# A change to a kernel

A Trainium2 kernel in raw Bass. Each change is traced through the code before it is run; then its result is given, and at the end why.

## The inputs

The reference program's inputs, by name, type and shape:

~~~text
x: float32 [8, 128, 512]
ctx_4096: float32 [8, 128, 512]
mask_BxSxS2_bk0: bool [8, 128, 128]
g_xattn: float32 [1]
g_ffn: float32 [1]
L0_xattn_position_bias: float32 [32, 128, 128]
L0_xattn_ln_weight: float32 [512]
L0_xattn_w_q: float32 [4096, 512]
L0_xattn_w_k: float32 [4096, 512]
L0_xattn_w_v: float32 [4096, 512]
L0_xattn_w_out: float32 [512, 4096]
L0_ffn_base_W: float32 [512, 512]
L0_ffn_base_b: float32 [512]
L0_ffn_router_W: float32 [15, 512]
L0_ffn_router_b: float32 [15]
L0_ffn_A: float32 [8, 16, 512]
L0_ffn_B: float32 [8, 512, 16]
L0_ffn_expert_map: int32 [15]
~~~

## The kernel

This version passes the check below. Parts that the changes do not touch are left out, as marked.

~~~python
from contextlib import ExitStack
import concourse.bass as bass
from concourse import mybir
F32 = mybir.dt.float32
F32R = mybir.dt.float32r
U8 = mybir.dt.uint8
I32 = mybir.dt.int32
ALU = mybir.AluOpType
ACT = mybir.ActivationFunctionType
AX = mybir.AxisListType
P = 128
B, S, D = 8, 128, 512
H, DH = 32, 128
DC = D // P
HALVES = 2
BH = B // HALVES
TH = BH * S
G = H // 2
UNITS = 4 * G
NR, E, R = 15, 8, 16
ER = E * R
RW = ER + 16
LN_EPS = 1e-5
RMS_EPS = 1e-5
LORA_SCALE = 2.0
MASKED = 2.0 ** 100
def build(nc, x, ctxT, mask, g_xattn, g_ffn, bias, lnw, wqk, wv, wo, baseT, base_b, loraR, router_b,
          lora_B, expert_map, out):
    with ExitStack() as ctx:
        def sb(name, shape, dt=F32):
            return ctx.enter_context(nc.sbuf_tensor(name, shape, dt))
        def psum(name, shape):
            return ctx.enter_context(nc.psum_tensor(name, shape, F32))
        def sem(name):
            return ctx.enter_context(nc.semaphore(name))
# ... lines 36 to 66 left out
        tgate = sb("tgate", [P, 2])
        half_neg = sb("half_neg", [P, BH])
        bn6 = sb("bn6", [P, 2, BH, 6])
        mv = sb("mv", [P, 2, BH, 2])
        rstd_in, rstd = sb("rstd_in", [P, 2, BH]), sb("rstd", [P, 2, BH])
        rms_in, rms_r = sb("rms_in", [P, 2, BH]), sb("rms_r", [P, 2, BH])
        negmean = sb("negmean", [P, 2, BH])
# ... lines 74 to 91 left out
        QP = psum("QP", [P, TH])
# ... lines 93 to 123 left out
        q_hi_done, k_hi_done, p_hi_done, a_hi_done = (sem(n) for n in (
            "q_hi_done", "k_hi_done", "p_hi_done", "a_hi_done"))
        q_lo_done, k_lo_done, p_lo_done, a_lo_done = (sem(n) for n in (
            "q_lo_done", "k_lo_done", "p_lo_done", "a_lo_done"))
        small_s_done, small_a_done, exp_done = sem("small_s_done"), sem("small_a_done"), sem("exp_done")
        bm_done, bms_done, a_rest_done = sem("bm_done"), sem("bms_done"), sem("a_rest_done")
# ... lines 130 to 133 left out
        f_w_hi, f_w_lo = sem("f_w_hi"), sem("f_w_lo")
        f_u, f_x1, f_bn, f_mv = sem("f_u"), sem("f_x1"), sem("f_bn"), sem("f_mv")
        f_stat, f_rstd, f_y = sem("f_stat"), sem("f_rstd"), sem("f_y")
        f_yt, f_yhi, f_ylo = sem("f_yt"), sem("f_yhi"), sem("f_ylo")
        f_rl, f_lg, f_chain, f_exp = sem("f_rl"), sem("f_lg"), sem("f_chain"), sem("f_exp")
# ... lines 139 to 141 left out
        def reached(eng, s, n):
            if not isinstance(n, int) or n > 0:
                eng.wait_ge(s, n)
        def f32(ap):
            return ap.bitcast(F32)
        def rows(half):
            return slice(half * TH, (half + 1) * TH)
        def tok(j):
            return slice(j * S, (j + 1) * S)
        def out_tiles_before(u, half, p):
            return 2 * (u - p) - 4
        w_base_hi = qk_hi.ap().rearrange("p a b c d -> p (a b c d)").rearrange("p (c n) -> p c n", c=DC)
        w_base_lo = qk_lo.ap().rearrange("p a b c d -> p (a b c d)").rearrange("p (c n) -> p c n", c=DC)
# ... lines 155 to 161 left out
        RL = [Vb.ap().rearrange("p a b -> p (a b)")[:, 0:2 * RW].rearrange("p (i n) -> p i n", i=2),
# ... lines 163 to 175 left out
        def _(sp):
# ... lines 177 to 182 left out
            sp.dma_start(qk_raw[:, 0, :, :, :], wqk[0, :, :, :, :]).then_inc(ld_qk[0], 16)
            sp.dma_start(row_bc[:, :], lnw.broadcast_to([P, D])).then_inc(ld_lnw, 16)
            sp.dma_start(qk_raw[:, 1, :, :, :], wqk[1, :, :, :, :]).then_inc(ld_qk[1], 16)
            sp.dma_start(bias_sb[:, 0, :], bias[0, :, :]).then_inc(ld_bias[0], 16)
            sp.dma_start(acc[:, BH:B, :], x[:, BH:B, :]).then_inc(ld_x[BH], 16)
            sp.wait_ge(c_lo_done, DC)
            sp.dma_start(stage[:, :, :], ctxT[:, :, rows(1)]).then_inc(ld_c[DC], 16)
            sp.dma_start(bias_sb[:, 1, :], bias[1, :, :]).then_inc(ld_bias[1], 16)
            sp.dma_start(o_raw[:, :, :], wo[0, :, :, :]).then_inc(ld_o, 16)
            sp.dma_start(gate[:, 0:1], g_xattn.broadcast_to([P, 1])).then_inc(ld_gate, 16)
            sp.dma_start(gate[:, 1:2], g_ffn.broadcast_to([P, 1])).then_inc(ld_gate, 16)
            sp.dma_start(rb_bc[:, :], router_b.broadcast_to([P, NR])).then_inc(ld_small, 16)
            sp.dma_start(emap[:, :], expert_map.broadcast_to([P, NR])).then_inc(ld_small, 16)
            def next_group(g):
                sp.wait_ge(qk_lo_done, 2 * g + 1)
                sp.dma_start(qk_raw[:, 0, :, :, :], wqk[2 * g + 2, :, :, :, :]).then_inc(ld_qk[0], 16)
                sp.wait_ge(wv_lo_done, g + 1)
                sp.dma_start(v_raw[:, :, :], wv[g + 1, :, :, :]).then_inc(ld_wv, 16)
                sp.wait_ge(qk_lo_done, 2 * g + 2)
                sp.dma_start(qk_raw[:, 1, :, :, :], wqk[2 * g + 3, :, :, :, :]).then_inc(ld_qk[1], 16)
                sp.wait_ge(bm_done, 4 * g + 3)
                sp.dma_start(bias_sb[:, 0, :], bias[2 * g + 2, :, :]).then_inc(ld_bias[0], 16)
                sp.wait_ge(bm_done, 4 * g + 4)
                sp.dma_start(bias_sb[:, 1, :], bias[2 * g + 3, :, :]).then_inc(ld_bias[1], 16)
                sp.wait_ge(wo_lo_done, g + 1)
                sp.dma_start(o_raw[:, :, :], wo[g + 1, :, :, :]).then_inc(ld_o, 16)
            next_group(0)
            sp.wait_ge(xn_done, B)
            sp.dma_start(row_bc[:, :], base_b.broadcast_to([P, D])).then_inc(ld_bb, 16)
            sp.wait_ge(c_lo_done, 2 * DC)
            sp.dma_start(stage[:, :, :], baseT).then_inc(ld_base, 16)
            with sp.Fori(1, G - 1) as g:
                next_group(g)
            sp.wait_ge(wv_lo_done, G)
            sp.dma_start(v_raw[:, :, 0:RW], loraR).then_inc(ld_lora, 16)
            sp.wait_ge(qk_lo_done, 2 * G)
            sp.dma_start(x_again, x[:, 0:BH, :]).then_inc(ld_x2[0], 16)
            sp.wait_ge(wo_lo_done, G)
            sp.dma_start(o_raw[:, 0, :], lora_B).then_inc(ld_loraB, 16)
            sp.wait_ge(f_u, BH)
            sp.dma_start(x_again, x[:, BH:B, :]).then_inc(ld_x2[1], 16)
            for j in range(B):
                sp.wait_ge(f_out, j + 1)
                sp.dma_start(out[:, j, :], out_ring[j % 2]).then_inc(stored[j % 2], 16)
            for done in stored:
                sp.wait_ge(done, 16 * (B // 2))
        @block.gpsimd
        def _(pool):
            pool.memset(ident[:, :], 0.0).then_inc(ident_zero, 1)
            pool.memset(half_neg[:, :], -0.5).then_inc(consts_done, 1)
            pool.iota(eidx[:, :], pattern=[[1, E]], base=0, channel_multiplier=0).then_inc(consts_done, 1)
            pool.wait_ge(ident_zero, 1)
            pool.affine_select(out=ident[:, :], in_=ident[:, :], compare_op=ALU.not_equal, fill=1.0,
                               base=0, pattern=[[-1, P]], channel_multiplier=1).then_inc(ident_done, 1)
            pool.wait_ge(consts_done, 2)
            def split_qk_lo(n, p):
                pool.wait_ge(qk_hi_done, n + 1)
                pool.tensor_tensor(qk_lo[:, p, :, :, :], qk_raw[:, p, :, :, :], f32(qk_hi[:, p, :, :, :]),
                                   ALU.subtract).then_inc(qk_lo_done, 1)
            def split_wv_lo(g):
                pool.wait_ge(wv_hi_done, g + 1)
                pool.tensor_tensor(v_lo[:, :, :], v_raw[:, :, :], f32(v_hi[:, :, :]),
                                   ALU.subtract).then_inc(wv_lo_done, 1)
            def root(h):
                pool.wait_ge(stats_done, 3 * h + 1)
                pool.tensor_tensor(rstd[:, h, :], rstd_in[:, h, :], half_neg[:, :], ALU.pow).then_inc(rstd_done, 1)
                pool.wait_ge(stats_done, 3 * h + 3)
                pool.tensor_tensor(rms_r[:, h, :], rms_in[:, h, :], half_neg[:, :], ALU.pow).then_inc(rms_done, 1)
            def bias_and_mask(g, s):
                t, p, half = 4 * g + s, s % 2, s // 2
                reached(pool, bms_done, t)
                if s < 2:
                    pool.wait_ge(ld_bias[p], 16 * (g + 1))
                if isinstance(g, int) and t == 0:
                    pool.wait_ge(mask_done, 1)
                one = bias_sb[:, p, :].rearrange("p (a k) -> p a k", a=1)
                pool.tensor_tensor(bm[:, :, :], maskneg[:, half * BH:(half + 1) * BH, :],
                                   one.broadcast_to([P, BH, S]), ALU.add).then_inc(bm_done, 1)
            def step(g, s):
                t, first = 4 * g + s, isinstance(g, int) and g == 0
                if not (first and t < 1):
                    reached(pool, s_done, t - 1)
                    pool.wait_ge(small_s_done, t)
                    pool.wait_ge(bm_done, t)
                    pool.tensor_tensor(bms[:, :, :], bm[:, :, :], small_s[:, :, :], ALU.add).then_inc(bms_done, 1)
                if not (first and t < 2):
                    a_remainder(t - 2, ((s - 2) % 4) // 2, s % 2)
                if s == 3 and not (isinstance(g, int) and g == G - 1):
                    split_qk_lo(2 * g + 2, 0)
                if s == 0 and not first:
                    split_qk_lo(2 * g + 1, 1)
                bias_and_mask(g, s)
                if s == 2 and not (isinstance(g, int) and g == G - 1):
                    split_wv_lo(g + 1)
            def a_remainder(u, half, p):
                reached(pool, a_lo_done, u)
                pool.wait_ge(small_a_done, u + 1)
                pool.wait_ge(a_hi_done, u + 1)
                pool.tensor_tensor(a_rest[:, :], small_a[:, :], f32(A_hi[:, half, p, :]),
                                   ALU.subtract).then_inc(a_rest_done, 1)
            def context_lo(c):
                pool.wait_ge(c_hi_done, DC + c + 1)
                pool.tensor_tensor(cT_lo[:, c, rows(1)], stage[:, c, :], f32(cT_hi[:, c, rows(1)]),
                                   ALU.subtract).then_inc(c_lo_done, 1)
            split_wv_lo(0)
            root(0)
            split_qk_lo(0, 0)
            split_qk_lo(1, 1)
            step(0, 0)
            context_lo(0)
            root(1)
            for c in range(1, DC):
                context_lo(c)
            for s in range(1, 4):
                step(0, s)
            with pool.Fori(1, G - 1) as g:
                for s in range(4):
                    step(g, s)
            for s in range(4):
                step(G - 1, s)
            def bms_last():
                reached(pool, s_done, UNITS - 1)
                pool.wait_ge(small_s_done, UNITS)
                pool.wait_ge(bm_done, UNITS)
                pool.tensor_tensor(bms[:, :, :], bm[:, :, :], small_s[:, :, :], ALU.add).then_inc(bms_done, 1)
            def late_low(n, dst, src, hi):
                pool.wait_ge(f_w_hi, n + 1)
                pool.tensor_tensor(dst, src, f32(hi), ALU.subtract).then_inc(f_w_lo, 1)
            def late_root(h):
                pool.wait_ge(f_stat, h + 1)
                pool.tensor_tensor(rstd[:, h, :], rstd_in[:, h, :], half_neg[:, :], ALU.pow).then_inc(f_rstd, 1)
            late_low(0, v_lo[:, :, 0:RW], v_raw[:, :, 0:RW], v_hi[:, :, 0:RW])
            late_low(1, w_base_lo[:, 0:2, :], stage[:, 0:2, :], w_base_hi[:, 0:2, :])
            late_root(0)
            bms_last()
            a_remainder(UNITS - 2, 1, 0)
            late_low(2, w_base_lo[:, 2:4, :], stage[:, 2:4, :], w_base_hi[:, 2:4, :])
            late_low(3, w_loraB_lo, o_raw[:, 0, :], w_loraB_hi)
            a_remainder(UNITS - 1, 1, 1)
            pool.wait_ge(f_tb, 1)
            for j in range(B):
                if j == 2:
                    late_root(1)
                pool.wait_ge(f_x1, j + 1)
                reached(pool, f_out, j - 1)
                if j < 2:
                    pool.wait_ge(exp_done, UNITS)
                    pool.wait_ge(bms_done, UNITS)
                pool.tensor_tensor(x1b[j % 2], acc[:, j, :], row_bc[:, :], ALU.add).then_inc(f_x1b, 1)
        @block.scalar
        def _(act):
            def high(dst, src, done):
                act.activation(dst, src, ACT.Copy).then_inc(done, 1)
            def context_hi(h, c):
                act.wait_ge(ld_c[c if h == 0 else DC], 16)
                high(cT_hi[:, c, rows(h)], stage[:, c, :], c_hi_done)
            def centred(j):
                h, i = j // BH, j % BH
                act.wait_ge(mean_done, h + 1)
                act.activation(acc[:, j, :], acc[:, j, :], ACT.Identity,
                               bias=negmean[:, h, i:i + 1]).then_inc(centred_done, 1)
            def hidden(j):
                h, i = j // BH, j % BH
                act.wait_ge(rstd_done, h + 1)
                act.wait_ge(xn_done, j + 1)
                act.activation(acc[:, j, :], acc[:, j, :], ACT.Identity,
                               scale=rstd[:, h, i:i + 1]).then_inc(hidden_done, 1)
            def x_hi(j):
                act.wait_ge(xt_psum, j + 1)
                high(xT_hi[:, :, tok(j)], xT_bank[j].rearrange("p (c n) -> p c n", c=DC), x_hi_done)
            def split_qk_hi(g, p):
                act.wait_ge(ld_qk[p], 16 * (g + 1))
                reached(act, k_done, 4 * g - 1 + p)
                high(qk_hi[:, p, :, :, :], qk_raw[:, p, :, :, :], qk_hi_done)
            def split_wv_hi(g):
                act.wait_ge(ld_wv, 16 * (g + 1))
                reached(act, v_done, 4 * g)
                high(v_hi[:, :, :], v_raw[:, :, :], wv_hi_done)
            def split_wo_hi(g):
                act.wait_ge(ld_o, 16 * (g + 1))
                reached(act, o_done, 8 * g)
                high(o_hi[:, :, :], o_raw[:, :, :], wo_hi_done)
            def small_scores(u):
                act.wait_ge(scores_done, u + 1)
                reached(act, bms_done, u)
                act.activation(small_s[:, :, :], Sb[:, :, 1, :], ACT.Copy).then_inc(small_s_done, 1)
            def attention_hi(u, half, p):
                act.wait_ge(pv_done, u + 1)
                reached(act, o_done, out_tiles_before(u, half, p))
                high(A_hi[:, half, p, :].rearrange("p (b q) -> p b q", b=BH), Ab[:, :, 0, :], a_hi_done)
                reached(act, a_rest_done, u)
                act.activation(small_a[:, :].rearrange("p (b q) -> p b q", b=BH), Ab[:, :, 1, :],
                               ACT.Copy).then_inc(small_a_done, 1)
            def exponentials(u):
                act.wait_ge(max_done, u + 1)
                reached(act, norm_done, u)
                for i in range(BH):
                    last = act.activation(p_exp[:, i, :], s_sb[:, i, :], ACT.Exp, bias=negmax[:, i:i + 1],
                                          accum_out=rowsum[:, i:i + 1])
                last.then_inc(exp_done, 1)
            def probs_hi(u):
                act.wait_ge(pt_done, u + 1)
                reached(act, pv_done, u)
                high(P_hl[:, :, 0, :], QP[:, :].rearrange("p (b q) -> p b q", b=BH), p_hi_done)
            def v_piece_hi(v, i):
                act.wait_ge(v_done, v + 1)
                if i == 0:
                    reached(act, pv_done, v - 2)
                if i == 2:
                    reached(act, pv_done, v - 2)
                bank = V_bank1 if isinstance(v, int) and v == 1 else Vb[:, :, :]
                high(V_hi[:, 2 * i:2 * i + 2, :], bank, v_hi_done)
            def q_hi(t):
                act.wait_ge(q_done, t + 1)
                reached(act, scores_done, t)
                high(Q_hi[:, :], QP[:, :], q_hi_done)
            def k_hi(t):
                act.wait_ge(k_done, t + 1)
                reached(act, scores_done, t)
                high(K_hl[:, :, 0, :], Kb[:, :].rearrange("p (b k) -> p b k", b=BH), k_hi_done)
            def step(g, s):
                t = 4 * g + s
                first, last = (isinstance(g, int) and g == n for n in (0, G - 1))
                small_scores(t - 1)
                if first and s == 1:
                    q_hi(t)
                    for j in range(BH, B):
                        x_hi(j)
                    exponentials(t - 1)
                else:
                    attention_hi(t - 2, ((s - 2) % 4) // 2, s % 2)
                    exponentials(t - 1)
                    q_hi(t)
                if last and s == 3:
                    feed_forward_hi(0)
                    feed_forward_hi(1)
                k_hi(t)
                if first and s < 3:
                    hidden(BH + 2 * s - 2)
                    hidden(BH + 2 * s - 1)
                if s == 3 and not last:
                    split_qk_hi(g + 1, 0)
                if s == 0:
                    split_qk_hi(g, 1)
                probs_hi(t - 1)
                if not (last and s == 3):
                    v_piece_hi(t + 1, (s + 1) % 4)
                if s == 2:
                    if not last:
                        split_wv_hi(g + 1)
                    split_wo_hi(g)
            def feed_forward_hi(n):
                if n == 0:
                    act.wait_ge(ld_lora, 16)
                    act.wait_ge(v_done, UNITS)
                    high(v_hi[:, :, 0:RW], v_raw[:, :, 0:RW], f_w_hi)
                elif n == 1:
                    act.wait_ge(ld_base, 16)
                    act.wait_ge(k_done, UNITS - 1)
                    high(w_base_hi[:, 0:2, :], stage[:, 0:2, :], f_w_hi)
                elif n == 2:
                    act.wait_ge(k_done, UNITS)
                    high(w_base_hi[:, 2:4, :], stage[:, 2:4, :], f_w_hi)
                else:
                    act.wait_ge(ld_loraB, 16)
                    act.wait_ge(pv_done, UNITS - 2)
                    high(w_loraB_hi, o_raw[:, 0, :], f_w_hi)
            split_wv_hi(0)
            for c in range(DC):
                context_hi(0, c)
            centred(0)
            split_qk_hi(0, 0)
# ... lines 455 to 473 left out
                step(0, s)
                if s == 1:
                    act.wait_ge(ld_gate, 32)
                    act.activation(tgate[:, :], gate[:, :], ACT.Tanh).then_inc(tanh_done, 1)
            with act.Fori(1, G - 1) as g:
                for s in range(4):
                    step(g, s)
            for s in range(4):
                step(G - 1, s)
            def y_hi(j):
                act.wait_ge(f_yt, j + 1)
                high(xT_hi[:, :, tok(j)], yT_bank[j % 2].rearrange("p (c n) -> p c n", c=DC), f_yhi)
            def route_exp(h):
                act.wait_ge(f_lg, h + 1)
                act.activation(le[:, :, :], lg[:, :, :], ACT.Exp).then_inc(f_exp, 1)
            def hw_hi(h):
                act.wait_ge(f_hwt, h + 1)
                reached(act, f_base, BH * h)
                high(hwT_hi[:, :], Kb[:, :], f_hwhi)
            small_scores(UNITS - 1)
            y_hi(0)
            y_hi(1)
            attention_hi(UNITS - 2, 1, 0)
            y_hi(2)
            exponentials(UNITS - 1)
            y_hi(3)
            feed_forward_hi(2)
            feed_forward_hi(3)
            probs_hi(UNITS - 1)
            route_exp(0)
            attention_hi(UNITS - 1, 1, 1)
            hw_hi(0)
            for j in range(BH, B):
                y_hi(j)
            route_exp(1)
            hw_hi(1)
        @block.vector
        def _(dve):
            def low(dst, src, hi, done):
                dve.tensor_tensor(dst, src, f32(hi), ALU.subtract).then_inc(done, 1)
            def context_lo(c):
                dve.wait_ge(c_hi_done, c + 1)
                low(cT_lo[:, c, rows(0)], stage[:, c, :], cT_hi[:, c, rows(0)], c_lo_done)
            def layernorm_stats(h):
                for i in range(BH):
                    dve.wait_ge(ld_x[i if h == 0 else BH], 16)
                    dve.bn_stats(bn6[:, h, i, :], acc[:, BH * h + i, :]).then_inc(bn_done, 1)
                for i in range(BH):
                    dve.wait_ge(bn_done, 2 * BH * h + i + 1)
                    dve.bn_aggr(mv[:, h, i, :], bn6[:, h, i, :]).then_inc(bn_done, 1)
                dve.wait_ge(bn_done, 2 * BH * (h + 1))
                dve.tensor_scalar(rstd_in[:, h, :], mv[:, h, :, 1], LN_EPS, None, ALU.add).then_inc(stats_done, 1)
                dve.tensor_scalar(negmean[:, h, :], mv[:, h, :, 0], -1.0, None, ALU.mult).then_inc(mean_done, 1)
            def rms_stats(h):
                dve.wait_ge(rstd_done, h + 1)
                dve.tensor_tensor(rms_in[:, h, :], mv[:, h, :, 1], rstd[:, h, :], ALU.mult).then_inc(ms_done, 1)
                dve.wait_ge(ms_done, h + 1)
                dve.tensor_tensor(rms_in[:, h, :], rms_in[:, h, :], rstd[:, h, :], ALU.mult).then_inc(stats_done, 1)
                dve.wait_ge(stats_done, 3 * h + 2)
                dve.tensor_scalar(rms_in[:, h, :], rms_in[:, h, :], RMS_EPS, None, ALU.add).then_inc(stats_done, 1)
            def norm_scales(h):
                dve.wait_ge(rms_done, h + 1)
                dve.tensor_tensor(norm_scale[:, h, :], rstd[:, h, :], rms_r[:, h, :], ALU.mult).then_inc(scale_done, 1)
            def normed(j):
                h, i = j // BH, j % BH
                if j == 0:
                    dve.wait_ge(ld_lnw, 16)
                if i == 0:
                    dve.wait_ge(scale_done, h + 1)
                dve.wait_ge(centred_done, j + 1)
                if j >= BH:
                    dve.wait_ge(xt_psum, j - BH + 1)
                dve.scalar_tensor_tensor(out=xn_at[j % BH], in0=acc[:, j, :], scalar=norm_scale[:, h, i:i + 1],
                                         in1=row_bc[:, :], op0=ALU.mult, op1=ALU.mult).then_inc(xn_done, 1)
            def x_lo(j):
                dve.wait_ge(x_hi_done, j + 1)
                low(xT_lo[:, :, tok(j)], xT_bank[j].rearrange("p (c n) -> p c n", c=DC),
                    xT_hi[:, :, tok(j)], x_lo_done)
            def mask_valid():
                dve.wait_ge(ld_mask, 16)
                dve.tensor_reduce(valid[:, :], mask8, AX.X, ALU.max).then_inc(valid_done, 1)
            def mask_negative():
                dve.tensor_scalar(maskneg[:, :, :], mask8, 1.0, MASKED, ALU.subtract, ALU.mult).then_inc(mask_done, 1)
            def scores(u):
                reached(dve, exp_done, u)
                dve.wait_ge(bms_done, u + 1)
                dve.tensor_tensor(s_sb[:, :, :], Sb[:, :, 0, :], bms[:, :, :], ALU.add).then_inc(s_done, 1)
                dve.wait_ge(s_done, u + 1)
                dve.tensor_reduce(negmax[:, :], s_sb[:, :, :], AX.X, ALU.max, negate=True).then_inc(max_done, 1)
            def attention_lo(u, half, p):
                dve.wait_ge(a_rest_done, u + 1)
                dve.tensor_tensor(A_lo[:, half, p, :].rearrange("p (b q) -> p b q", b=BH), Ab[:, :, 0, :],
                                  a_rest[:, :].rearrange("p (b q) -> p b q", b=BH), ALU.add).then_inc(a_lo_done, 1)
            def normalise(u, half):
                dve.wait_ge(exp_done, u + 1)
                dve.reciprocal(rinv[:, :], rowsum[:, :]).then_inc(rinv_done, 1)
                dve.wait_ge(rinv_done, u + 1)
                dve.tensor_tensor(rscale[:, :], rinv[:, :], valid[:, half * BH:(half + 1) * BH],
                                  ALU.mult).then_inc(rscale_done, 1)
                dve.wait_ge(rscale_done, u + 1)
                reached(dve, pt_done, u)
                scale = rscale[:, :].rearrange("p (b o) -> p b o", o=1).broadcast_to([P, BH, S])
                dve.tensor_tensor(p_norm[:, :, :], p_exp[:, :, :], scale, ALU.mult).then_inc(norm_done, 1)
            def probs_lo(u):
                dve.wait_ge(p_hi_done, u + 1)
                low(P_hl[:, :, 1, :], QP[:, :].rearrange("p (b q) -> p b q", b=BH), P_hl[:, :, 0, :], p_lo_done)
            def v_piece_lo(v, i):
                dve.wait_ge(v_hi_done, v + 1)
                bank = V_bank1 if isinstance(v, int) and v == 1 else Vb[:, :, :]
                low(V_lo[:, 2 * i:2 * i + 2, :], bank, V_hi[:, 2 * i:2 * i + 2, :], v_lo_done)
            def add_out(n, j):
                dve.wait_ge(o_done, n + 1)
                dve.tensor_tensor(acc[:, j, :], Ob[:, :], acc[:, j, :], ALU.add).then_inc(acc_done, 1)
            def q_lo(t):
                dve.wait_ge(q_hi_done, t + 1)
                low(Q_lo[:, :], QP[:, :], Q_hi[:, :], q_lo_done)
            def k_lo(t):
                dve.wait_ge(k_hi_done, t + 1)
                low(K_hl[:, :, 1, :], Kb[:, :].rearrange("p (b k) -> p b k", b=BH), K_hl[:, :, 0, :], k_lo_done)
            def split_wo_lo(g):
                dve.wait_ge(wo_hi_done, g + 1)
                low(o_lo[:, :, :], o_raw[:, :, :], o_hi[:, :, :], wo_lo_done)
            def step(g, s):
                t = 4 * g + s
                first, last = (isinstance(g, int) and g == n for n in (0, G - 1))
                if first and s == 3:
                    dve.wait_ge(hidden_done, B)
                if s == 3:
                    split_wo_lo(g)
                if first and s == 1:
                    x_lo(4)
                    dve.wait_ge(xt_psum, 7)
                scores(t - 1)
                if not (first and t < 2):
                    attention_lo(t - 2, ((s - 2) % 4) // 2, s % 2)
                if first and s == 1:
                    q_lo(t)
                    x_lo(5)
                    x_lo(6)
                    x_lo(7)
                normalise(t - 1, ((s - 1) % 4) // 2)
                if not (first and s == 1):
                    q_lo(t)
                if last and s == 3:
                    return
                k_lo(t)
                o, j = t - 3, 2 * ((s - 3) % 4)
                if not (first and t < 3):
                    add_out(2 * o, j)
                probs_lo(t - 1)
                v_piece_lo(t + 1, (s + 1) % 4)
                if not (first and t < 3):
                    add_out(2 * o + 1, j + 1)
            chained = [0]
            def tick(ins):
                chained[0] += 1
                ins.then_inc(f_chain, 1)
                dve.wait_ge(f_chain, chained[0])
            def x_plus_gated(j):
                dve.wait_ge(acc_done, 2 * UNITS - 2 * B + j + 1)
                if j % BH == 0:
                    dve.wait_ge(ld_x2[j // BH], 16)
                    dve.wait_ge(tanh_done, 1)
                dve.scalar_tensor_tensor(out=acc[:, j, :], in0=acc[:, j, :], scalar=tgate[:, 0:1],
                                         in1=x_again[:, j % BH, :], op0=ALU.mult, op1=ALU.add).then_inc(f_u, 1)
            def x1(j):
                n = 2 * UNITS - B + j
                dve.wait_ge(o_done, n + 1)
                dve.wait_ge(f_u, j + 1)
                dve.scalar_tensor_tensor(out=acc[:, j, :], in0=late_bank[n], scalar=tgate[:, 0:1],
                                         in1=acc[:, j, :], op0=ALU.mult, op1=ALU.add).then_inc(f_x1, 1)
            def x1_spread(j):
                dve.wait_ge(f_x1, j + 1)
                dve.bn_stats(bn6[:, j // BH, j % BH, :], acc[:, j, :]).then_inc(f_bn, 1)
            def x1_stats(j):
                dve.wait_ge(f_bn, j + 1)
                dve.bn_aggr(mv[:, j // BH, j % BH, :], bn6[:, j // BH, j % BH, :]).then_inc(f_mv, 1)
            def half_x1(h):
                for i in range(BH + 2):
                    if i < BH:
                        x1(BH * h + i)
                    if 0 < i <= BH:
                        x1_spread(BH * h + i - 1)
                    if i > 1:
                        x1_stats(BH * h + i - 2)
                ffn_rstd_in(h)
            def ffn_rstd_in(h):
                dve.wait_ge(f_mv, BH * (h + 1))
                dve.tensor_scalar(rstd_in[:, h, :], mv[:, h, :, 1], LN_EPS, None, ALU.add).then_inc(f_stat, 1)
            def y(j):
                h, i = j // BH, j % BH
                if i == 0:
                    dve.wait_ge(f_rstd, h + 1)
                if j == 0:
                    dve.wait_ge(f_w_lo, 1)
                reached(dve, f_yt, j - 1)
                dve.tensor_scalar(y_ring[j % 2], acc[:, j, :], mv[:, h, i, 0:1], rstd[:, h, i:i + 1],
                                  ALU.subtract, ALU.mult).then_inc(f_y, 1)
            def y_lo(j):
                dve.wait_ge(f_yhi, j + 1)
                low(xT_lo[:, :, tok(j)], yT_bank[j % 2].rearrange("p (c n) -> p c n", c=DC),
                    xT_hi[:, :, tok(j)], f_ylo)
            def router_constants():
                dve.wait_ge(ld_small, 32)
                dve.wait_ge(consts_done, 2)
                tick(dve.tensor_copy(emap_f[:, :], emap[:, :]))
                tick(dve.tensor_copy(eidx_f[:, :], eidx[:, :]))
                for e in range(E):
                    ins = dve.tensor_scalar(onehot[:, e, :], emap_f[:, :], eidx_f[:, e:e + 1], LORA_SCALE,
                                            ALU.is_equal, ALU.mult)
                tick(ins)
                dve.wait_ge(ld_bb, 16)
                dve.wait_ge(tanh_done, 1)
                dve.tensor_scalar(row_bc[:, :], row_bc[:, :], tgate[:, 1:2], None, ALU.mult).then_inc(f_tb, 1)
            def route(h):
                for k in range(2):
                    dve.wait_ge(f_rl, 2 * h + k + 1)
                    bc = rb_bc[:, :].rearrange("p (a n) -> p a n", a=1).broadcast_to([P, 2, NR])
                    tick(dve.tensor_tensor(lg[:, 2 * k:2 * k + 2, :], RL[k][:, :, ER:ER + NR], bc, ALU.add))
                tick(dve.tensor_reduce(lmax[:, :], lg[:, :, :], AX.X, ALU.max))
                top = lmax[:, :].rearrange("p (b o) -> p b o", o=1).broadcast_to([P, BH, NR])
                dve.tensor_tensor(lg[:, :, :], lg[:, :, :], top, ALU.subtract).then_inc(f_lg, 1)
                dve.wait_ge(f_exp, h + 1)
                tick(dve.tensor_reduce(lsum[:, :], le[:, :, :], AX.X, ALU.add))
                tick(dve.reciprocal(lrec[:, :], lsum[:, :]))
                inv = lrec[:, :].rearrange("p (b o) -> p b o", o=1).broadcast_to([P, BH, NR])
                tick(dve.tensor_tensor(probs[:, :, :], le[:, :, :], inv, ALU.mult))
                for i in range(BH):
                    ins = dve.max(top8[:, i, :], probs[:, i, :])
                tick(ins)
                for i in range(BH):
                    ins = dve.match_replace(rest[:, i, :], top8[:, i, :], probs[:, i, :], 0.0)
                tick(ins)
                tick(dve.tensor_tensor(chosen[:, :, :], probs[:, :, :], rest[:, :, :], ALU.subtract))
                sel = chosen[:, :, :].rearrange("p i (a n) -> p i a n", a=1).broadcast_to([P, BH, E, NR])
                one = onehot[:, :, :].rearrange("p (a e) n -> p a e n", a=1).broadcast_to([P, BH, E, NR])
                tick(dve.tensor_tensor(picked[:, :, :, :], sel, one, ALU.mult))
                tick(dve.tensor_reduce(we[:, :, :], picked[:, :, :, :], AX.X, ALU.add))
                reached(dve, f_hwt, h)
                dve.wait_ge(pt_done, UNITS)
# ... lines 714 to 718 left out
            def hw_lo(h):
                dve.wait_ge(f_hwhi, h + 1)
                low(hwT_lo[:, :], Kb[:, :], hwT_hi[:, :], f_hwlo)
            def result(j):
                dve.wait_ge(f_base, j + 1)
                dve.wait_ge(f_x1b, j + 1)
                reached(dve, stored[j % 2], 16 * (j // 2))
                dve.scalar_tensor_tensor(out=out_ring[j % 2], in0=base_bank[j % BH], scalar=tgate[:, 1:2],
                                         in1=x1b[j % 2], op0=ALU.mult, op1=ALU.add).then_inc(f_out, 1)
            for c in range(DC):
                context_lo(c)
            layernorm_stats(0)
            mask_valid()
            rms_stats(0)
            mask_negative()
            norm_scales(0)
            v_piece_lo(0, 0)
            for j in range(BH):
                normed(j)
            v_piece_lo(1, 1)
            for j in range(BH):
                x_lo(j)
            layernorm_stats(1)
            k_lo(0)
            q_lo(0)
            rms_stats(1)
            norm_scales(1)
            for j in range(BH, B):
                normed(j)
            for s in range(1, 4):
                step(0, s)
            router_constants()
            with dve.Fori(1, G - 1) as g:
                for s in range(4):
                    step(g, s)
            for s in range(4):
                step(G - 1, s)
                if s == 1:
                    for j in range(BH):
                        x_plus_gated(j)
            half_x1(0)
            k_lo(UNITS - 1)
            probs_lo(UNITS - 2)
            y(0)
            y(1)
            y_lo(0)
            y(2)
            y_lo(1)
            y(3)
            scores(UNITS - 1)
            y_lo(2)
            attention_lo(UNITS - 2, 1, 0)
            y_lo(3)
            normalise(UNITS - 1, 1)
            for j in range(BH, B):
                x_plus_gated(j)
            probs_lo(UNITS - 1)
            route(0)
            attention_lo(UNITS - 1, 1, 1)
            hw_lo(0)
            half_x1(1)
            result(0)
            y(4)
            result(1)
            y(5)
            y_lo(4)
            y(6)
            y_lo(5)
            y(7)
            y_lo(6)
            y_lo(7)
            result(2)
            result(3)
            route(1)
            hw_lo(1)
            for j in range(BH, B):
                result(j)
        @block.tensor
        def _(pe):
            def product(dst, w_hi, w_lo, m_hi, m_lo, start, stop):
                pe.matmul(dst, w_lo, m_hi, start=start, stop=False)
                pe.matmul(dst, w_hi, m_lo, start=False, stop=False)
                return pe.matmul(dst, w_hi, m_hi, start=False, stop=stop)
            def x_transpose(j):
                pe.wait_ge(xn_done, j + 1)
                if j >= BH:
                    pe.wait_ge(x_lo_done, 5 if j == 7 else j - BH + 1)
                for c in range(DC):
                    last = pe.transpose(xT_bank[j][:, c * P:(c + 1) * P], xn_at[j % BH][:, c * P:(c + 1) * P],
                                        ident[:, :])
                last.then_inc(xt_psum, 1)
            def project(bank, p, which, source_hi, source_lo, half, done):
                for c in range(DC):
                    last = product(bank, qk_hi[:, p, which, c, :], qk_lo[:, p, which, c, :],
                                   source_hi[:, c, rows(half)], source_lo[:, c, rows(half)], c == 0, c == DC - 1)
                last.then_inc(done, 1)
            def v_piece(v, g, i):
                in_other = isinstance(v, int) and v == 1
                if not in_other:
                    reached(pe, v_lo_done, v)
                bank = V_bank1 if in_other else Vb[:, :, :]
                if i == 0:
                    pe.wait_ge(wv_lo_done, g + 1)
                for k in range(2):
                    j = 2 * i + k
                    for c in range(DC):
                        last = product(bank[:, k, :], cT_hi[:, c, tok(j)], cT_lo[:, c, tok(j)],
                                       v_hi[:, c, :], v_lo[:, c, :], c == 0, c == DC - 1)
                last.then_inc(v_done, 1)
            def out_tile(n, g, j):
                bank = late_bank.get(n, Ob[:, :]) if isinstance(n, int) else Ob[:, :]
                if isinstance(n, int) and n > 2 * UNITS - B:
                    reached(pe, f_x1, n - 1 - (2 * UNITS - B))
                else:
                    reached(pe, acc_done, n)
                half, b = j // BH, j % BH
                if j == 0:
                    pe.wait_ge(wo_lo_done, g + 1)
                if j % BH == 0:
                    pe.wait_ge(a_lo_done, 4 * g + 2 * half + 2)
                for p in range(2):
                    last = product(bank, A_hi[:, half, p, tok(b)], A_lo[:, half, p, tok(b)],
                                   o_hi[:, p, :], o_lo[:, p, :], p == 0, p == 1)
                last.then_inc(o_done, 1)
            def transpose_probs(u):
                pe.wait_ge(norm_done, u + 1)
                for b in range(BH):
                    last = pe.transpose(QP[:, tok(b)], p_norm[:, b, :], ident[:, :])
                last.then_inc(pt_done, 1)
            def scores(u):
                pe.wait_ge(q_lo_done, u + 1)
                pe.wait_ge(k_lo_done, u + 1)
                reached(pe, s_done, u)
                reached(pe, small_s_done, u)
                for b in range(BH):
                    pe.matmul(Sb[:, b, :, :], Q_hi[:, tok(b)], K_hl[:, b, :, :], start=True, stop=False)
                    last = pe.matmul(Sb[:, b, 0, :], Q_lo[:, tok(b)], K_hl[:, b, 0, :], start=False, stop=True)
                last.then_inc(scores_done, 1)
            def apply_probs(u, half, p, v_pieces):
                pe.wait_ge(p_lo_done, u + 1)
                pe.wait_ge(v_lo_done, v_pieces)
                reached(pe, a_lo_done, u)
                reached(pe, small_a_done, u)
                for b in range(BH):
                    j, cols = BH * half + b, slice(p * DH, (p + 1) * DH)
                    pe.matmul(Ab[:, b, :, :], V_hi[:, j, cols], P_hl[:, b, :, :], start=True, stop=False)
                    last = pe.matmul(Ab[:, b, 0, :], V_lo[:, j, cols], P_hl[:, b, 0, :], start=False, stop=True)
                last.then_inc(pv_done, 1)
            def y_transpose(j):
                pe.wait_ge(f_y, j + 1)
                reached(pe, f_ylo, j - 1)
                if j == 0:
                    pe.wait_ge(p_lo_done, UNITS - 1)
                if j == 1:
                    pe.wait_ge(k_lo_done, UNITS)
                if j == BH:
                    pe.wait_ge(f_x1, B)
                for c in range(DC):
                    last = pe.transpose(yT_bank[j % 2][:, c * P:(c + 1) * P], y_ring[j % 2][:, c * P:(c + 1) * P],
                                        ident[:, :])
                last.then_inc(f_yt, 1)
            def q_of(t, g, s):
                if s < 2:
                    pe.wait_ge(qk_lo_done, 2 * g + s % 2 + 1)
                reached(pe, p_lo_done, t - 1)
                project(QP[:, :], s % 2, 0, xT_hi, xT_lo, s // 2, q_done)
            def k_of(t, g, s):
                if s < 2:
                    pe.wait_ge(qk_lo_done, 2 * g + s % 2 + 1)
                reached(pe, k_lo_done, t)
                project(Kb[:, :], s % 2, 1, cT_hi, cT_lo, s // 2, k_done)
            def step(g, s):
                t = 4 * g + s
                first, last = (isinstance(g, int) and g == n for n in (0, G - 1))
                final = last and s == 3
                if first and s == 1:
                    k_of(t, g, s)
                    scores(0)
                q_of(t, g, s)
                if final:
                    pe.wait_ge(v_lo_done, UNITS)
                    for j in range(BH):
                        out_tile(2 * UNITS - 8 + j, g, j)
                if not (first and s == 1):
                    k_of(t, g, s)
                o, j = t - 3, 2 * ((s - 3) % 4)
                og = g if s == 3 else g - 1
                outs = not final and not (first and t < 3)
                if outs:
                    out_tile(2 * o, og, j)
                if first and s == 1:
                    for n in range(BH, B):
                        x_transpose(n)
                    pe.wait_ge(c_lo_done, 2 * DC)
                if not final:
                    v_piece(t + 1, g + (s == 3), (s + 1) % 4)
                pe.wait_ge(q_lo_done, t + 1)
                transpose_probs(t - 1)
                if outs:
                    out_tile(2 * o + 1, og, j + 1)
                scores(t)
                if final:
                    y_transpose(0)
                    y_transpose(1)
                u_half, u_p = ((s - 1) % 4) // 2, (s - 1) % 2
                u_g4 = 4 * (g if s > 0 else g - 1)
                apply_probs(t - 1, u_half, u_p, u_g4 + 2 * u_half + 2)
            pe.wait_ge(c_lo_done, DC)
            v_piece(0, 0, 0)
            v_piece(1, 0, 1)
            pe.wait_ge(ident_done, 1)
            for j in range(BH):
                x_transpose(j)
            k_of(0, 0, 0)
            pe.wait_ge(x_lo_done, BH)
            q_of(0, 0, 0)
            pe.wait_ge(v_lo_done, 2)
            step(0, 1)
            pe.wait_ge(x_lo_done, B)
            step(0, 2)
            step(0, 3)
            with pe.Fori(1, G - 1) as g:
                for s in range(4):
                    step(g, s)
            for s in range(4):
                step(G - 1, s)
            def lora_and_router(h):
                pe.wait_ge(f_w_lo, 1)
                reached(pe, f_hw, h)
                if h == 0:
# ... lines 949 to 957 left out
            def base(j):
                i = j % BH
                pe.wait_ge(f_w_lo, 3)
                if j == 0:
                    pe.wait_ge(s_done, UNITS)
                    pe.wait_ge(small_s_done, UNITS)
                if j == 2:
                    pe.wait_ge(a_lo_done, UNITS)
                reached(pe, f_out, j - BH + 1)
                for c in range(DC):
                    product(base_bank[i], xT_hi[:, c, tok(j)], xT_lo[:, c, tok(j)],
                            w_base_hi[:, c, :], w_base_lo[:, c, :], c == 0, False)
            def hw_transpose(h):
                pe.wait_ge(f_hw, h + 1)
                pe.wait_ge(f_ylo, BH * (h + 1))
                for i in range(BH):
                    last = pe.transpose(Kb[:, tok(i)], hw[:, i, :], ident[:, :])
                last.then_inc(f_hwt, 1)
            def lora_out(j):
                i = j % BH
                pe.wait_ge(f_hwlo, j // BH + 1)
                pe.wait_ge(f_w_lo, 4)
                product(base_bank[i], hwT_hi[:, tok(i)], hwT_lo[:, tok(i)], w_loraB_hi, w_loraB_lo,
                        False, True).then_inc(f_base, 1)
            y_transpose(2)
            y_transpose(3)
            lora_and_router(0)
            pe.wait_ge(f_ylo, BH)
            transpose_probs(UNITS - 1)
            base(0)
            apply_probs(UNITS - 1, 1, 1, UNITS)
            base(1)
            hw_transpose(0)
# ... lines 991 to 997 left out
            lora_out(1)
            y_transpose(4)
            y_transpose(5)
            base(3)
            y_transpose(6)
            y_transpose(7)
            lora_out(2)
            lora_out(3)
# ... lines 1006 to 1015 left out
_INPUTS = ["x", "ctxT", "mask", "g_xattn", "g_ffn", "bias", "lnw", "wqk", "wv", "wo", "baseT", "base_b",
           "loraR", "router_b", "lora_B", "expert_map"]
def kernel(x, ctx_4096, mask_BxSxS2_bk0, g_xattn, g_ffn, L0_xattn_position_bias, L0_xattn_ln_weight,
# ... lines 1019 to 1023 left out
    def by_chunk(w):
        return np.asarray(w).reshape(-1, DC, P).transpose(2, 1, 0)
    def heads(w, n):
        return np.asarray(w).reshape(H // n, n * DH, DC, P).transpose(0, 3, 2, 1)
    given = {
        "x": np.asarray(x).transpose(1, 0, 2),
# ... lines 1030 to 1048 left out
    args = [nc.dram_tensor(n, given[n].shape, mybir.dt.from_np(given[n].dtype), kind="ExternalInput").ap()
            for n in _INPUTS]
    args.append(nc.dram_tensor("out", (P, B, D), F32, kind="ExternalOutput").ap())
    build(nc, *args)
    result = run_bass_kernel_spmd(nc, [given], core_ids=[0]).results[0]["out"]
    return result.transpose(1, 0, 2)
~~~

## The check

Each version is built for the chip and then run in the instruction-level simulator with its race detector on. The run must end, and the outputs must be finite and agree with the reference within bounds. A version can fail by a data race, a semaphore race, a deadlock, NaN or inf, wrong values, a read of memory that it has not written, or a refusal by the build. The simulator fills memory that was never written with NaN and refuses most reads of bytes that still belong to an earlier tile.

## Change 1, to the kernel above

~~~diff
--- before.py
+++ after.py
@@ -308,12 +308,14 @@
             def late_low(n, dst, src, hi):
                 pool.wait_ge(f_w_hi, n + 1)
                 pool.tensor_tensor(dst, src, f32(hi), ALU.subtract).then_inc(f_w_lo, 1)
-            def late_root(h):
-                pool.wait_ge(f_stat, h + 1)
-                pool.tensor_tensor(rstd[:, h, :], rstd_in[:, h, :], half_neg[:, :], ALU.pow).then_inc(f_rstd, 1)
+            def late_root(r):
+                h, pair = r // 2, slice(2 * (r % 2), 2 * (r % 2) + 2)
+                pool.wait_ge(f_stat, r + 1)
+                pool.tensor_tensor(rstd[:, h, pair], rstd_in[:, h, pair], half_neg[:, 0:2], ALU.pow).then_inc(f_rstd, 1)
             late_low(0, v_lo[:, :, 0:RW], v_raw[:, :, 0:RW], v_hi[:, :, 0:RW])
             late_low(1, w_base_lo[:, 0:2, :], stage[:, 0:2, :], w_base_hi[:, 0:2, :])
             late_root(0)
+            late_root(1)
             bms_last()
             a_remainder(UNITS - 2, 1, 0)
             late_low(2, w_base_lo[:, 2:4, :], stage[:, 2:4, :], w_base_hi[:, 2:4, :])
@@ -322,7 +324,8 @@
             pool.wait_ge(f_tb, 1)
             for j in range(B):
                 if j == 2:
-                    late_root(1)
+                    late_root(2)
+                    late_root(3)
                 pool.wait_ge(f_x1, j + 1)
                 reached(pool, f_out, j - 1)
                 if j < 2:
@@ -425,7 +428,9 @@
                 if s == 0:
                     split_qk_hi(g, 1)
                 probs_hi(t - 1)
-                if not (last and s == 3):
+                if last and s == 3:
+                    feed_forward_hi(2)
+                else:
                     v_piece_hi(t + 1, (s + 1) % 4)
                 if s == 2:
                     if not last:
@@ -497,7 +502,6 @@
             y_hi(2)
             exponentials(UNITS - 1)
             y_hi(3)
-            feed_forward_hi(2)
             feed_forward_hi(3)
             probs_hi(UNITS - 1)
             route_exp(0)
@@ -656,14 +660,16 @@
                         x1_spread(BH * h + i - 1)
                     if i > 1:
                         x1_stats(BH * h + i - 2)
-                ffn_rstd_in(h)
-            def ffn_rstd_in(h):
-                dve.wait_ge(f_mv, BH * (h + 1))
-                dve.tensor_scalar(rstd_in[:, h, :], mv[:, h, :, 1], LN_EPS, None, ALU.add).then_inc(f_stat, 1)
+                    if i % 2 and i > 1:
+                        ffn_rstd_in(2 * h + i // 2 - 1)
+            def ffn_rstd_in(r):
+                dve.wait_ge(f_mv, 2 * r + 2)
+                h, pair = r // 2, slice(2 * (r % 2), 2 * (r % 2) + 2)
+                dve.tensor_scalar(rstd_in[:, h, pair], mv[:, h, pair, 1], LN_EPS, None, ALU.add).then_inc(f_stat, 1)
             def y(j):
                 h, i = j // BH, j % BH
-                if i == 0:
-                    dve.wait_ge(f_rstd, h + 1)
+                if i % 2 == 0:
+                    dve.wait_ge(f_rstd, j // 2 + 1)
                 if j == 0:
                     dve.wait_ge(f_w_lo, 1)
                 reached(dve, f_yt, j - 1)
@@ -682,6 +688,7 @@
                     ins = dve.tensor_scalar(onehot[:, e, :], emap_f[:, :], eidx_f[:, e:e + 1], LORA_SCALE,
                                             ALU.is_equal, ALU.mult)
                 tick(ins)
+            def gated_base_b():
                 dve.wait_ge(ld_bb, 16)
                 dve.wait_ge(tanh_done, 1)
                 dve.tensor_scalar(row_bc[:, :], row_bc[:, :], tgate[:, 1:2], None, ALU.mult).then_inc(f_tb, 1)
@@ -747,6 +754,8 @@
                 normed(j)
             for s in range(1, 4):
                 step(0, s)
+                if s == 2:
+                    gated_base_b()
             router_constants()
             with dve.Fori(1, G - 1) as g:
                 for s in range(4):
@@ -756,16 +765,16 @@
                 if s == 1:
                     for j in range(BH):
                         x_plus_gated(j)
-            half_x1(0)
             k_lo(UNITS - 1)
             probs_lo(UNITS - 2)
+            half_x1(0)
             y(0)
             y(1)
             y_lo(0)
             y(2)
+            scores(UNITS - 1)
             y_lo(1)
             y(3)
-            scores(UNITS - 1)
             y_lo(2)
             attention_lo(UNITS - 2, 1, 0)
             y_lo(3)
@@ -896,30 +905,34 @@
                     scores(0)
                 q_of(t, g, s)
                 if final:
+                    k_of(t, g, s)
+                    pe.wait_ge(q_lo_done, t + 1)
+                    transpose_probs(t - 1)
                     pe.wait_ge(v_lo_done, UNITS)
                     for j in range(BH):
                         out_tile(2 * UNITS - 8 + j, g, j)
+                    scores(t)
+                    y_transpose(0)
+                    y_transpose(1)
+                    apply_probs(t - 1, 1, 0, 4 * g + 4)
+                    return
                 if not (first and s == 1):
                     k_of(t, g, s)
                 o, j = t - 3, 2 * ((s - 3) % 4)
                 og = g if s == 3 else g - 1
-                outs = not final and not (first and t < 3)
+                outs = not (first and t < 3)
                 if outs:
                     out_tile(2 * o, og, j)
                 if first and s == 1:
                     for n in range(BH, B):
                         x_transpose(n)
                     pe.wait_ge(c_lo_done, 2 * DC)
-                if not final:
-                    v_piece(t + 1, g + (s == 3), (s + 1) % 4)
+                v_piece(t + 1, g + (s == 3), (s + 1) % 4)
                 pe.wait_ge(q_lo_done, t + 1)
                 transpose_probs(t - 1)
                 if outs:
                     out_tile(2 * o + 1, og, j + 1)
                 scores(t)
-                if final:
-                    y_transpose(0)
-                    y_transpose(1)
                 u_half, u_p = ((s - 1) % 4) // 2, (s - 1) % 2
                 u_g4 = 4 * (g if s > 0 else g - 1)
                 apply_probs(t - 1, u_half, u_p, u_g4 + 2 * u_half + 2)
~~~

### Trace

1. The hunks in order.
 - Pool `late_root` now takes `r` in 0..3, works on a two-column pair of `rstd`/`rstd_in`, and waits `f_stat` at r + 1. It is called as 0, 1, and later as 2, 3 at j == 2.
 - Scalar `feed_forward_hi(2)` moves from the tail into the last step, after `probs_hi(62)`. It touches `w_base_hi[:, 2:4, :]` and `f_w_hi`.
 - Vector `ffn_rstd_in` goes by pairs inside `half_x1`, and `y` waits `f_rstd` per pair.
 - Vector `gated_base_b` is split out of `router_constants` (`row_bc`, `ld_bb`, `tanh_done`, `f_tb`) and called after `step(0, 2)`.
 - The Vector tail moves `half_x1(0)` behind `k_lo(63)` and `probs_lo(62)`, and `scores(63)` ahead of `y_lo(1)`.
 - The final TensorE step is reordered (QP, Kb, Sb, late banks, yT banks), with an early return.

2. Pair indices of the root. `half_x1(0)` runs i = 0..5. The condition `i % 2 and i > 1` holds at i = 3 and i = 5, giving r = 0 and r = 1. At i = 3, `x1_stats(1)` has just been issued, so `f_mv` can reach 2, and the wait is `2 * r + 2` = 2. At i = 5 the wait is 4 after `x1_stats(3)`. For h = 1, r = 2 waits 6 and r = 3 waits 8, issued after `x1_stats(5)` and `x1_stats(7)`. Slices are 0:2 and 2:4 of BH = 4 columns, so all four are covered.

3. Consumers of the root. Pool waits `f_stat` at 1, 2, 3, 4 and raises `f_rstd` four times. `y(0)`, `y(2)`, `y(4)`, `y(6)` wait 1, 2, 3, 4, and each pair's odd y follows on the same queue behind that wait. `half_neg[:, 0:2]` is [P, 2], matching the slices, and Pool operands are all in SBUF. The `pow` form was already used there. The counts agree.

4. `feed_forward_hi(2)` earlier. It waits `k_done` at UNITS = 64 and overwrites what `qk_hi` held for p = 1. Could TensorE still be reading it for q? In the final step `q_of` is issued before `k_of`, and the TensorE page states that matmuls complete in program order, so `k_done` 64 covers both. `ld_base` was waited in `feed_forward_hi(1)`, which comes earlier in the same step. The order of `f_w_hi` remains 0, 1, 2, 3, matching `late_low(n)`. `late_low(2)` still waits 3.

5. Final TensorE step, t = 63. `q_of` waits `p_lo_done` 62. `k_of` waits `k_lo_done` 63, raised by the Vector step for 62. `transpose_probs(62)` needs `q_lo_done` 64 and `norm_done` 63, both from the Vector step (15, 3) before its return. The out tiles 120..123 need `acc_done` 120 for the first and `a_lo_done` 62 for the half, since `4 * 15 + 2 + 0` is not used: j = 0..3 gives half 0 and j % BH == 0 waits `4 * g + 2`.

6. Step 5's figure for the last wait is corrected: g = 15, half = 0 gives `4 * 15 + 0 + 2` = 62, raised by `attention_lo(61)` in the same Vector step. That closes. `scores(63)` then waits `k_lo_done` 64, from `k_lo(63)`, which Vector now issues before `half_x1(0)`. `k_hi(63)` on ScalarE needs `k_done` 64, already issued. `probs_lo(62)` needs `probs_hi(62)`, which needs `pt_done` 63, also issued.

7. Tail cycle test. `y_transpose(0)` waits `f_y` 1 and `p_lo_done` 63, and `y_transpose(1)` waits `f_y` 2 and `k_lo_done` 64. Vector `y(0)` needs `f_x1` from tiles 120..123, issued earlier, and Pool's root 0. Pool reaches it after `late_low(1)`, whose `f_w_hi` 2 comes before `k_hi(63)`. Vector `scores(63)` needs `bms_done` 64. `bms_last` sits behind `late_root(1)`, whose `f_stat` 2 comes from `half_x1(0)`, issued earlier. `small_s_done` 64 needs `scores_done` 64, issued before the y transposes. No cycle appears in the tail.

8. The moved `gated_base_b`. The caller is:
 `for s in range(1, 4): step(0, s); if s == 2: gated_base_b()`.
 So the Vector queue is step(0,1), step(0,2), `dve.wait_ge(ld_bb, 16)`, `dve.wait_ge(tanh_done, 1)`, multiply of `row_bc`, step(0,3). Before the change these waits came after step(0,3). Is the load free to arrive by then?

9. Who raises `ld_bb`: SP's `sp.dma_start(row_bc[:, :], base_b.broadcast_to([P, D])).then_inc(ld_bb, 16)`. SP issues it after `next_group(0)` and `sp.wait_ge(xn_done, B)`. The omitted SP lines at 177 to 182 come before the `lnw` load into the same `row_bc`, which the normalisation reads, so the printed load is the one that supplies base_b.

10. `next_group(0)` by hand: waits `qk_lo_done` 1, `wv_lo_done` 1, `qk_lo_done` 2, `bm_done` 3, `bm_done` 4, then `sp.wait_ge(wo_lo_done, g + 1)` = 1, then the `wo[1]` load. Only after that does SP pass to the `xn_done` wait and the base_b load.

11. Who raises `wo_lo_done` to 1? Its increment is in Vector `split_wo_lo(g)`, called only under `if s == 3` in `step`. The first call is in step(0,3), which stands behind `gated_base_b` on the Vector queue. Could another engine raise it? Pool splits qk and wv only, and ScalarE raises `wo_hi_done`. Thus Vector waits for `ld_bb` 16, SP waits for `wo_lo_done` 1 before issuing that DMA, and Vector cannot reach the split. The cycle has two members and depends on no timing.

12. The companion wait `tanh_done` is harmless: ScalarE issues the tanh after its step(0,1), on `ld_gate` 32, and both gate loads precede `next_group(0)` in SP. It does not open the cycle. Nor does the overwrite of `row_bc` matter, since the DMA never starts.

13. Weighing. The pair-wise root, the earlier weight split and the reordered tail close on their counts. The early `gated_base_b` makes a certain circular wait in group 0, with `ld_bb` at 0 and `wo_lo_done` at 0. It is met long before any output. No unordered access was found ahead of it. The forecast is a deadlock: Vector stuck on `ld_bb`, SP on `wo_lo_done`, the others stalling behind them.

Verdict before the run: it deadlocks (chance of passing: 2 in 100).

### Result

The version deadlocked.

~~~text
DeadlockException: Deadlock detected!
simulate(): machine quiescent with 7 timeline(s) still parked — deadlock:
  Core 0: DVE waits for SP, SP waits for PL, PL waits for ACT, ACT waits for DVE.
  The program has branches, so an instruction said to be still to come may never run.
  Core 0: DVE is stuck at I-1055 (EventSemaphore, just before kernel.py:694): ld_bb (Sem125) is 0 and must be >= 16. SP I-88 (DMACopy, kernel.py:211) would add 16, but comes 2 instructions after I-84, where SP is stuck.
  Core 0: SP is stuck at I-84 (DMACopy, kernel.py:206): bm_done (Sem171) is 3 and must be >= 4. PL I-235 (TensorTensor, kernel.py:259) would add 1, but comes 1 instruction after I-233, where PL is stuck; 8 more instructions would add to it.
  Core 0: PL is stuck at I-233 (TensorTensor, kernel.py:240): qk_hi_done (Sem149) is 2 and must be >= 3. ACT I-570 (Activation, kernel.py:338) would add 1, but comes 10 instructions after I-557, where ACT is stuck; 3 more instructions would add to it.
  Core 0: ACT is stuck at I-557 (EventSemaphore, just before kernel.py:383): max_done (Sem175) is 2 and must be >= 3. DVE I-1064 (TensorReduce, kernel.py:566) would add 1, but comes 6 instructions after I-1055, where DVE is stuck; 9 more instructions would add to it.
  Core 0: PE is stuck at I-1929 (EventSemaphore, just before kernel.py:808): wo_lo_done (Sem154) is 0 and must be >= 1. DVE I-1059 (TensorTensor, kernel.py:517) would add 1, but comes 3 instructions after I-1055, where DVE is stuck; 2 more instructions would add to it.
~~~

## Trying a fix

Step 11 found it: DVE holds at `ld_bb` 0 of 16. SP stops even earlier in `next_group(0)`, at `bm_done` 3 of 4, through PL's `qk_hi_done` 2 and ACT's `max_done` 2. Every link needs Vector's step(0, 3), so the call must follow it.

~~~diff
--- before.py
+++ after.py
@@ -755,5 +755,5 @@
             for s in range(1, 4):
                 step(0, s)
-                if s == 2:
+                if s == 3:
                     gated_base_b()
             router_constants()
~~~

With the call behind step(0, 3), Vector raises `max_done` 3 and `wo_lo_done` 1 first, so SP can finish `next_group(0)` and load base_b. The gate multiply stays split out and ahead of the router constants. The deadlock came before the tail, so that part is untried; its counts close by hand. The unprinted bank and ring aliases are the remaining risk. Chance of passing: 88 in 100.

The patched version passed the check.

The pass confirms that, with the call behind `step(0, 3)`, the ring is gone and the rest of the change gets through the check; it does not prove any other hunk alone, and the patched version was not run on a chip. The patch cures the fault but gives up the place of the multiply ahead of `step(0, 3)`. "so the call must follow it" is too strong: by the printed code, moving the `base_b` load together with its wait on `xn_done` ahead of `next_group(0)` on SP would also break the ring.

## Why change 1 failed

A wait must not stand ahead, on its own queue, of work that its increment depends on, through whatever engines the dependence runs. This comes from the code and the message. In the passing kernel the wait on `ld_bb` was inside `router_constants()`, behind `step(0, 3)`, and that place protected it. The Trainium skill's "Debugging Trainium Hangs" lists unsatisfiable semaphore waits as a cause of hangs, so a chip would hang too (not run).

The trace in hindsight. The forecast was right. Steps 8 to 11 decided it.

Step 13 is false in "SP on `wo_lo_done`": SP is stuck earlier, on `bm_done`. Step 10 listed that wait but nobody followed it. The two-member ring of step 11 is real in the code, though SP never reaches it; TensorE is the engine stuck on `wo_lo_done`.

Step 11 is also false in "Pool splits qk and wv only": Pool's `context_lo` and `late_low` split too, yet neither raises `wo_lo_done`.

Step 5's "is not used" is false: 4 * 15 + 0 + 2 = 62, as step 6 says. The result confirms `ld_bb` and `wo_lo_done` at 0. The pass of the patched version, which leaves the tail as the change wrote it, supports the closed tail steps.

To carry over. When a wait on a load is moved earlier on a compute queue, list every wait the issuing queue must pass before that load, and check that none depends, even through other engines, on work now behind the moved wait.
